# A change to a kernel

A Trainium2 kernel in raw Bass. Each change is traced through the code before it is run; then its result is given, and at the end why.

## The inputs

From the reference program:

~~~python
kernel_name = 'mk_lm_tower_d1_tok_ids1024_r4_8096b7'
~~~

The reference program's inputs, by name, type and shape:

~~~text
x: int32 [32, 128]
L0_tok_emb_W: float32 [256, 64]
L0_tok_emb_b: float32 [256]
L0_tok_Wq: float32 [256, 256]
L0_tok_bq: float32 [256]
L0_tok_Wk: float32 [256, 256]
L0_tok_bk: float32 [256]
L0_tok_Wv: float32 [256, 256]
L0_tok_bv: float32 [256]
L0_tok_Wo: float32 [256, 256]
L0_tok_bo: float32 [256]
L0_attn_Wq: float32 [256, 256]
L0_attn_Wk: float32 [256, 256]
L0_attn_Wv: float32 [256, 256]
L0_attn_Wbeta: float32 [256, 16]
L0_attn_Wg: float32 [256, 256]
L0_attn_Wout: float32 [256, 256]
L0_attn_ln_g: float32 [256]
L0_attn_ln_b: float32 [256]
L0_ffn_gate_w: float32 [32, 256]
L0_ffn_gate_b: float32 [32]
L0_ffn_w1: float32 [32, 257, 1024]
L0_ffn_w2: float32 [32, 1025, 256]
~~~

## The kernel

This version passes the check below. Parts that the changes do not touch are left out, as marked.

~~~python
import concourse.bass as bass
from concourse import mybir
from contextlib import ExitStack
F32 = mybir.dt.float32
I32 = mybir.dt.int32
ALU = mybir.AluOpType
ACT = mybir.ActivationFunctionType
AX = mybir.AxisListType
P = 128
B, T = 32, 128
E, C = 256, 64
H, D = 16, 16
X, HID, TOPK = 32, 1024, 8
KT = E // P
PAIRS = B // 2
HP = H // 2
GB = P // H
QB = P // X
QUADS = B // QB
NPROJ = 4 * E + H
HT = HID // P
EPS = 1e-5
BIG = 1e30
START = 16
class Chain:
    def __init__(self, eng, sem):
        self.eng, self.sem, self.base, self.k, self.i, self.per, self.first = eng, sem, 0, 0, None, 0, 0
# ... lines 28 to 31 left out
    def link(self, ins):
        self.k += 1
        ins.then_inc(self.sem, 1)
        self.eng.wait_ge(self.sem, self.value())
# ... lines 36 to 38 left out
        assert self.k == self.per, (self.k, self.per)
        self.base, self.k, self.i = self.base + (end - self.first) * self.per, 0, None
def tower(nc, a, out):
    with ExitStack() as life:
        sems = {}
        fresh = []
        def sem(name):
            assert name not in sems, name
            sems[name] = life.enter_context(nc.semaphore(name))
            if "chain" not in name:
                fresh.append(sems[name])
            return sems[name]
        def sb(ctx, name, shape, dt=F32, side=None):
            return ctx.enter_context(nc.sbuf_tensor(name, shape, dt, **({"side": side} if side else {})))
        def pb(ctx, name, width):
            return ctx.enter_context(nc.psum_tensor(name, [P, width], F32))
        def start(sp):
            for s in fresh:
                sp.sem_inc(s, START)
            fresh.clear()
        m = {"start": start, "vch": Chain(nc.vector, sem("v_chain")), "pch": Chain(nc.gpsimd, sem("p_chain"))}
        m["rec_out"] = nc.dram_tensor("rec_out", [B, E, T], F32, kind="Internal").ap()
        m["ident"] = sb(life, "ident", [P, P])
        m["mhalf"] = sb(life, "mhalf", [P, PAIRS])
        for name, shape in (("ln_gb", [P, 2, KT]), ("gb", [P, 1])):
            m[name] = sb(life, name, shape)
        pair_tab = sb(life, "pair_tab", [P, PAIRS, 2, E], side="right")
        late = sb(life, "late", [P, QB * HID], side="right")
        misc = sb(life, "misc", [P, HID], side="right")
        m["h_tab"], m["g_tab"] = pair_tab[:, :, 0], pair_tab[:, :, 1]
        m["onehot"] = late[:, 0:PAIRS * T].rearrange("p (r t) -> p r t", t=T)
        m["ao"] = [late[:, PAIRS * T + i * HID:PAIRS * T + (i + 1) * HID].rearrange("p (j k t) -> p j k t", k=KT, t=T)
                   for i in range(2)]
        m["w_out"] = misc[:, 0:KT * E].rearrange("p (k e) -> p k e", k=KT)
        m["gw"] = misc[0:X, KT * E:KT * E + E]
        m["sel"] = misc[:, 768:896].rearrange("p (q c) -> p q c", c=32)
        m["same_half"] = misc[:, 896:1024]
        for name, shape in (("cnt", [P, PAIRS]), ("stats6", [P, PAIRS, 6])):
            m[name] = sb(life, name, shape, side="right")
        held = life.enter_context(ExitStack())
        m["w_all"] = sb(held, "w_all", [P, KT, NPROJ])
        with ExitStack() as front:
            token_attention(nc, a, m, sem, lambda n, s, d=F32: sb(front, n, s, d))
        m["tab"] = sb(held, "tab", [P, PAIRS, 4, E])
        for name, shape in (("newton", [P, 4 * H]), ("norm2", [P, 2, 2 * H]), ("rnorm", [P, 2, 2 * H]),
                            ("sq", [P, 2, 2 * H, D]), ("beta", [P, PAIRS, H])):
            m[name] = sb(held, name, shape)
        with ExitStack() as front:
            recurrent_inputs(nc, a, m, sem, lambda n, s, d=F32: sb(front, n, s, d))
        with ExitStack() as mid:
            recurrence(nc, a, m, sem, lambda n, s, d=F32: sb(mid, n, s, d), lambda n, w: pb(mid, n, w))
        held.close()
        for name, shape in (("h2", [P, B, E]), ("picked", [P, QUADS, T]), ("merged", [P, KT, X, B]),
                            ("zy", [P, 3 * HID]), ("early", [P, 5, QB, HID])):
# ... lines 93 to 102 stand in the diff
            experts(nc, a, m, sem, lambda n, s, d=F32: sb(last, n, s, d), out)
def row_statistics(nc, ch, six, mean, var, tmp, eps):
    nc.vector.tensor_tensor(tmp, six[:, :, 1], six[:, :, 4], ALU.subtract)
    nc.vector.tensor_tensor(mean, six[:, :, 1], six[:, :, 4], ALU.add)
    ch.link(nc.vector.tensor_tensor(var, six[:, :, 2], six[:, :, 5], ALU.add))
    nc.vector.scalar_tensor_tensor(tmp, tmp, 0.25, tmp, ALU.mult, ALU.mult)
    nc.vector.tensor_scalar(mean, mean, 0.5, None, ALU.mult)
    ch.link(nc.vector.tensor_scalar(var, var, 1.0 / E, eps, ALU.mult, ALU.add))
    return nc.vector.tensor_tensor(var, var, tmp, ALU.add)
def inverse_root(nc, ch, x, y, t):
    ch.link(nc.vector.tensor_scalar(t.bitcast(I32), x.bitcast(I32), 1, None, ALU.logical_shift_right))
    ch.link(nc.vector.tensor_scalar(y.bitcast(I32), t.bitcast(I32), -1.0, float(0x5F3759DF), ALU.mult, ALU.add))
    for _ in range(3):
        ch.link(nc.vector.scalar_tensor_tensor(t, y, -0.5, y, ALU.mult, ALU.mult))
        ch.link(nc.vector.tensor_tensor(t, t, x, ALU.mult))
        ch.link(nc.vector.scalar_tensor_tensor(y, t, 1.5, y, ALU.add, ALU.mult))
def bcast_rows(vec, parts=P):
    return vec.partition_broadcast(parts)
def token_attention(nc, a, m, sem, sb):
    ident, onehot, h_tab = m["ident"], m["onehot"], m["h_tab"]
    emb_w = sb("emb_w", [P, KT, C])
    emb_bc = sb("emb_bc", [P, KT])
    w_nat = sb("w_nat", [P, 4, KT, E])
    w_t = sb("w_t", [P, 4, KT, E])
    bqk = sb("bqk", [P, 2, KT])
    bq_s = sb("bq_s", [P, KT])
    bv_b, bo_b = sb("bv_b", [P, E]), sb("bo_b", [P, E])
    tok = sb("tok", [P, PAIRS, T], I32)
    cid = sb("cid", [P, 1])
    col_head = sb("col_head", [P, GB])
    row_half = sb("row_half", [P, 2])
    ident64 = sb("ident64", [P, C])
    cnt, stats6, same_half = m["cnt"], m["stats6"], m["same_half"]
    cnt1, absent = sb("cnt1", [P, PAIRS]), sb("absent", [P, PAIRS])
    log_diag = sb("log_diag", [P, PAIRS, C])
    logc = sb("logc", [P, PAIRS, C])
    emb_t = sb("emb_t", [P, KT, P])
    q_t = sb("q_t", [P, KT, P])
    k_heads = sb("k_heads", [P, KT, GB, C])
    v_tab = sb("v_tab", [P, E])
    v_pair = sb("v_pair", [P, HP, 2, D])
    base = sb("base", [P, E])
    score = sb("score", [P, H, C])
    with ExitStack() as ctx:
        ps = [ctx.enter_context(nc.psum_tensor(f"s_ps{i}", [P, 512], F32)) for i in range(8)]
        block = ctx.enter_context(nc.Block())
        ld_w = [sem(f"ld_w{n}") for n in range(4)]
        ld_e, ld_bq, ld_bv, ld_x = (sem(n) for n in ("ld_e", "ld_bq", "ld_bv", "ld_x"))
        id_ok, bq_ok, masks, w_tp, w_cp = (sem(n) for n in ("id_ok", "bq_ok", "masks", "w_tp", "w_cp"))
        emb_ok, q_mm, q_ok, k_ok = (sem(n) for n in ("emb_ok", "q_mm", "q_ok", "k_ok"))
        s_mm, e_tp, c_dg, c_mm, c1_ok, ln_ok = (sem(n) for n in ("s_mm", "e_tp", "c_dg", "c_mm", "c1_ok", "ln_ok"))
        def weights(eng, n):
            w = ("L0_tok_Wq", "L0_tok_Wk", "L0_tok_Wv", "L0_tok_Wo")[n]
            eng.dma_start(w_nat[:, n], a[w].rearrange("(k p) i -> p k i", p=P)).then_inc(ld_w[n], 16)
        @block.sync
        def _(sp):
            for n in range(2):
                weights(sp, n)
            for s in range(2):
                src = a["x"].rearrange("(s r) t -> s (r t)", s=2)[s]
                sp.dma_start(tok[s * C:(s + 1) * C].rearrange("p r t -> p (r t)"), src.partition_broadcast(C))\
                    .then_inc(ld_x, 16)
            for n in range(2, 4):
                weights(sp, n)
        @block.scalar
        def _(act):
# ... lines 169 to 196 left out
            for k in range(2):
                act.wait_ge(c_mm, START + k + 1)
                nc.scalar.copy(logc[:, k * PAIRS // 2:(k + 1) * PAIRS // 2], ps[6 + k][:].rearrange("p (r c) -> p r c", c=C))
            copy_scores(1)
        @block.gpsimd
        def _(pool):
# ... lines 203 to 222 left out
            nc.gpsimd.tensor_tensor(ident64[:], ident[:, 0:C], ident[:, C:P], ALU.add).then_inc(masks, 1)
# ... lines 224 to 229 left out
        def _(dve):
            ch = m["vch"]
            dve.wait_ge(ld_e, START + 32)
            for k in range(KT):
                for s in range(2):
                    last = nc.vector.tensor_scalar(emb_t[:, k, s * C:(s + 1) * C], emb_w[:, k], emb_bc[:, k:k + 1],
                                                   None, ALU.add)
# ... lines 237 to 243 left out
            def keys(k):
                nc.vector.scalar_tensor_tensor(k_heads[:, k], ps[1][:, k * C:(k + 1) * C].unsqueeze(1)
                                               .broadcast_to([P, GB, C]), bqk[:, 1, k:k + 1],
                                               col_head[:].unsqueeze(2).broadcast_to([P, GB, C]), ALU.add, ALU.mult)\
# ... lines 248 to 252 left out
            ch.link(nc.vector.scalar_tensor_tensor(cnt1[:], absent[:], BIG, cnt1[:], ALU.mult, ALU.add))
            nc.vector.tensor_tensor(log_diag[:], ident64[:].unsqueeze(1).broadcast_to([P, PAIRS, C]),
                                    cnt1[:].unsqueeze(2).broadcast_to([P, PAIRS, C]), ALU.mult).then_inc(c_dg, 1)
# ... lines 256 to 258 left out
            ch.link(nc.vector.tensor_tensor(v_tab[:], ps[5][:, 0:E], bv_b[:], ALU.add))
# ... lines 260 to 262 left out
            ch.link(nc.vector.tensor_tensor(base[:], ps[5][:, E:2 * E], bo_b[:], ALU.add))
        @block.tensor
        def _(pe):
# ... lines 266 to 304 left out
            for k in range(2):
                nc.tensor.matmul(ps[6 + k][:], same_half[:],
                                 log_diag[:, k * PAIRS // 2:(k + 1) * PAIRS // 2].rearrange("p r c -> p (r c)"),
                                 start=True, stop=True).then_inc(c_mm, 1)
            scores(1)
    with ExitStack() as ctx:
# ... lines 311 to 327 left out
        def par(name):
            return [sem(f"{name}{i}") for i in range(2)]
# ... lines 330 to 333 left out
        TURNS = PAIRS // 2
# ... lines 335 to 343 left out
        def run(eng, work, enter=None, leave=None):
            prefix = turns(work)
            next(prefix)
            with eng.Fori(2, TURNS) as t:
# ... lines 348 to 355 left out
        ld_a = sem("ld_a")
        m["ld_a"] = ld_a
        @block.sync
        def _(sp):
            m["start"](sp)
            w_all = m["w_all"]
            for n, w in enumerate(("L0_attn_Wq", "L0_attn_Wk", "L0_attn_Wv", "L0_attn_Wg")):
                sp.dma_start(w_all[:, :, n * E:(n + 1) * E], a[w].rearrange("(k p) o -> p k o", p=P)).then_inc(ld_a, 16)
            sp.dma_start(w_all[:, :, 4 * E:], a["L0_attn_Wbeta"].rearrange("(k p) o -> p k o", p=P)).then_inc(ld_a, 16)
        @block.gpsimd
        def _(pool):
            def logits(i, s):
                pool.wait_ge(ex_ok[s], START + i)
                nc.gpsimd.tensor_tensor(logit[s][:], score[:],
                                        logc[:, bass.ds(2 * i + s, 1)].broadcast_to([P, H, C]), ALU.add)\
                    .then_inc(sc_ok[s], 1)
            def partial_sums(i, s):
# ... lines 373 to 375 left out
                nc.gpsimd.tensor_tensor(half[s][:], p[:, :, 0:C // 2], p[:, :, C // 2:], ALU.add).then_inc(hf_ok[s], 1)
# ... lines 377 to 379 left out
                nc.gpsimd.tensor_tensor(quarter[s][:], half[s][:, :, 0:C // 4], half[s][:, :, C // 4:], ALU.add)\
# ... lines 381 to 498 left out
UNITS = PAIRS * UN
TV = 2 * PAIRS
# ... lines 501 to 503 left out
def recurrent_inputs(nc, a, m, sem, sb):
# ... lines 505 to 507 left out
    wn = sb("wn", [P, PAIRS])
    wm = sb("wm", [P, 2, PAIRS])
    dm = sb("dm", [P, PAIRS])
    ex2 = sb("ex2", [P, PAIRS])
    mean_row, var_row = sb("mean_row", [P, PAIRS]), sb("var_row", [P, PAIRS])
    mean_b = sb("mean_b", [P, PAIRS])
    varb = sb("varb", [P, 2, PAIRS])
    rstd = sb("rstd", [P, 2, PAIRS])
    shift_b = sb("shift_b", [P, PAIRS])
    newton, norm2, rnorm, sq, beta = (m[n] for n in ("newton", "norm2", "rnorm", "sq", "beta"))
    with ExitStack() as ctx:
# ... lines 519 to 523 left out
        ps = [ctx.enter_context(nc.psum_tensor(f"st_ps{i}", [P, 512], F32)) for i in range(2)]
# ... lines 525 to 528 left out
        def par(name):
            return [sem(f"{name}{i}") for i in range(2)]
        w_ok, sum_mm, sh_ok, rd_ok = (sem(n) for n in ("w_ok", "sum_mm", "sh_ok", "rd_ok"))
        x_ok, xt_mm, xt_ok, qk_mm, vg_mm, raw_ok, bt_ok, sg_ok, vg_free = (
            par(n) for n in ("x_ok", "xt_mm", "xt_ok", "qk_mm", "vg_mm", "raw_ok", "bt_ok", "sg_ok", "vg_free"))
        TURNS = PAIRS // 2
        @block.sync
        def _(sp):
            m["start"](sp)
        @block.vector
        def _(dve):
# ... lines 540 to 545 left out
            ch.link(nc.vector.tensor_tensor(dm[:], mean_r, ps[0][:, 0:PAIRS], ALU.subtract))
            ch.link(nc.vector.tensor_tensor(ex2[:], dm[:], dm[:], ALU.mult))
            ch.link(nc.vector.tensor_tensor(ex2[:], ex2[:], var_r, ALU.add))
            nc.vector.tensor_tensor(wm[:, 1], wn[:], ex2[:], ALU.mult).then_inc(w_ok, 1)
            nc.vector.tensor_copy(mean_b[:], ps[0][:, 0:PAIRS])
            dve.wait_ge(sum_mm, START + 2)
            ch.link(nc.vector.tensor_scalar(varb[:, 0], ps[1][:, 0:PAIRS], EPS, None, ALU.add))
            ch.link(nc.vector.scalar_tensor_tensor(varb[:, 1], varb[:, 0], EPS, var_r, ALU.mult, ALU.add))
            flat = [v[:].rearrange("p n r -> p (n r)") for v in (varb, rstd)]
            inverse_root(nc, ch, flat[0], flat[1], newton[:, 0:2 * PAIRS])
            nc.vector.scalar_tensor_tensor(shift_b[:], mean_b[:], -1.0, rstd[:, 0], ALU.mult, ALU.mult)\
                .then_inc(sh_ok, 1)
            def rows(i, s):
# ... lines 559 to 578 left out
            def step(i, ahead=True):
                for s in range(2):
                    values(i, s)
                    if ahead:
                        rows(i + 2, s)
# ... lines 584 to 588 left out
            for i in range(2):
                for s in range(2):
                    rows(i, s)
# ... lines 592 to 633 left out
        def _(pe):
            for n in range(2):
                pe.wait_ge(w_ok, START + n + 1)
                nc.tensor.matmul(ps[n][:, 0:PAIRS], same_half[:], wm[:, n], start=True, stop=True).then_inc(sum_mm, 1)
# ... lines 638 to 692 left out
def recurrence(nc, a, m, sem, sb, pb):
# ... lines 694 to 707 left out
    TURNS = PAIRS // 2
    with ExitStack() as ctx:
        block = ctx.enter_context(nc.Block())
        (k_ok, st_ok, q_mm, q_ok, x_mm, u_mm, a_ok, t_dve, t_pool, t_act, sc_ok, rd_ok, sm_ok, oe_ok) = (
            sem(n) for n in ("rk_ok", "rst_ok", "rq_mm", "rq_ok", "rx_mm", "ru_mm", "ra_ok", "rt_dve", "rt_pool",
                             "rt_act", "rsc_ok", "rrd_ok", "rsm_ok", "roe_ok"))
        o_st = [sem(f"rec_st{k}") for k in range(KT)]
        o_w, o_ld = sem("o_w"), [sem(f"o_ld{i}") for i in range(2)]
        m["o_st"], m["o_w"], m["o_ld"] = o_st, o_w, o_ld
        @block.sync
        def _(sp):
            m["start"](sp)
            dst = rec_out.rearrange("(i b r) (k m j) t -> i r k j m b t", b=2, r=2, k=KT, j=IB)
            def store(i, w):
                v = 4 * i + w
                sp.wait_ge(oe_ok, START + v + 1)
                for ii in range(IB):
                    sp.dma_start(dst[bass.ds(i, 1), w // 2, w % 2, ii].rearrange("o m b t -> (o m) b t"),
                                 osb[w % 2][32 * ii:32 * ii + 32]).then_inc(o_st[w % 2], 16)
            load_output_constants(sp, a, m, o_w)
            for q in range(2):
                for w in range(4):
                    store(q, w)
                for k in range(KT):
                    sp.wait_ge(o_st[k], START + 64 * 2 * (q + 1))
                load_quad(sp, m, q)
# ... lines 734 to 767 left out
        def _(act):
# ... lines 769 to 795 left out
            def mirror(i, n):
                x = Unit(i, n)
                act.wait_ge(t_dve, START + 3 * x.v + 1)
                rows = xtab[x.k][:].rearrange("p i (h j) -> p i h j", j=D)
                nc.scalar.copy(rows[:, D // 2:, :, 0:D // 2],
                               rows[:, 0:D // 2, :, D // 2:].rearrange("p j h i -> p i h j")).then_inc(t_act, 1)
# ... lines 802 to 823 left out
        def _(dve):
# ... lines 825 to 836 left out
            def scan(i, n):
# ... lines 838 to 841 left out
                nc.vector.tensor_tensor_scan(state[n % 4][:], fac[n % 2][:], ps_u[n % 2][:], 0.0, ALU.mult, ALU.add)\
# ... lines 843 to 853 left out
            for s in range(2):
                last = class_rows(nc, ch, m, PAIRS - 2 + s, s)
# ... lines 856 to 860 left out
        def _(pe):
# ... lines 862 to 867 left out
            def expand(dst, col, stationary, pos):
                last = None
                for b in range(2):
                    rows = slice(b * C, (b + 1) * C)
                    last = nc.tensor.matmul(dst[:, b * 512 + col * T:b * 512 + (col + 1) * T], stationary[rows],
                                            pos[rows], start=True, stop=True)
# ... lines 874 to 940 left out
def table_views(m, dst, x, which, half):
    rows = slice(half * D // 2, (half + 1) * D // 2)
    feat = m["tab"][:, bass.ds(x.pair, 1), 2 + which, x.k * P:(x.k + 1) * P].rearrange("p o (h i) -> p i (o h)", i=D)
    return (dst[x.k][:, rows].rearrange("p i (h j) -> p i h j", j=D),
            feat[:, rows].unsqueeze(3).broadcast_to([P, D // 2, HB, D]))
def load_output_constants(eng, a, m, done):
    eng.dma_start(m["w_out"][:], a["L0_attn_Wout"].rearrange("(k p) o -> p k o", p=P)).then_inc(done, 16)
    for n, w in enumerate(("L0_attn_ln_g", "L0_attn_ln_b")):
        eng.dma_start(m["ln_gb"][:, n], a[w].rearrange("(k p) -> p k", p=P), allow_slow_non_contiguous=True)\
            .then_inc(done, 16)
    eng.dma_start(m["gw"][:], a["L0_ffn_gate_w"]).then_inc(done, 16)
    for j in range(QB):
        eng.dma_start(m["gb"][j * X:(j + 1) * X], a["L0_ffn_gate_b"].unsqueeze(1)).then_inc(done, 16)
def load_quad(eng, m, i):
    eng.dma_start(m["ao"][i % 2][:].rearrange("p j k t -> p (j k) t"),
                  m["rec_out"][QB * i:QB * (i + 1)].rearrange("b (k p) t -> p (b k) t", p=P)).then_inc(m["o_ld"][i % 2], 16)
def recurrent_outputs(nc, a, m, sem, sb):
    ident, onehot, h_tab, g_tab, mhalf, ao = m["ident"], m["onehot"], m["h_tab"], m["g_tab"], m["mhalf"], m["ao"]
    h2, picked, merged = m["h2"], m["picked"], m["merged"]
# ... lines 960 to 962 left out
    mv = sb("mv_q", [P, 2, QB, 2])
    ve = sb("ve_q", [P, 2, QB])
    rs = sb("rs_q", [P, 2, QB])
    neg, shift = sb("neg_q", [P, QB]), sb("shift_q", [P, QB])
    idle = sb("idle", [P, TOPK])
    z = m["zy"][:, 0:HID].rearrange("p (j e) -> p j e", e=E)
    y_t = [m["zy"][:, (i + 1) * HID:(i + 2) * HID].rearrange("p (s k q t) -> p s k q t", s=2, k=KT, q=2)
           for i in range(2)]
    x2 = [sb(f"x2_{i}", [P, QB, E]) for i in range(2)]
    x2_t = sb("x2_t", [P, KT, QB, T])
    lg = sb("lg_q", [P, T])
    nmx = sb("nmx", [P, 1])
    den = sb("den", [P, 1])
    rden = sb("rden_q", [P, 1])
    pr = sb("pr", [P, T])
    top8 = sb("top8", [P, TOPK])
    rep = sb("rep", [P, T])
    pm_t = sb("pm_t", [P, P])
    msb = sb("msb", [P, E])
    with ExitStack() as ctx:
        ps_a = ctx.enter_context(nc.psum_tensor("pq_a", [P, QB, E], F32))
        ps_z = ctx.enter_context(nc.psum_tensor("pq_z", [P, KT, QB, T], F32))
        ps_h = ctx.enter_context(nc.psum_tensor("pq_h", [P, 2, 512], F32))
        ps_l = ctx.enter_context(nc.psum_tensor("pq_l", [P, 512], F32))
        ps_m = ctx.enter_context(nc.psum_tensor("pq_m", [P, 512], F32))
        names = ("o_gwt", "o_gwt_ok", "o_at", "o_bn", "o_pow", "o_zn", "o_zt", "o_ev", "o_gt", "o_y", "o_h", "o_hc",
                 "o_bn2", "o_pow2", "o_x", "o_xt", "o_xtok", "o_lg", "o_nm", "o_ex", "o_pm", "o_pt", "o_ptok", "o_mm",
                 "o_mmc", "o_mt", "o_mc")
        (o_gwt, o_gwt_ok, o_at, o_bn, o_pow, o_zn, o_zt, o_ev, o_gt, o_y, o_h, o_hc, o_bn2, o_pow2, o_x, o_xt, o_xtok,
         o_lg, o_nm, o_ex, o_pm, o_pt, o_ptok, o_mm, o_mmc, o_mt, o_mc) = (sem(n) for n in names)
        o_ld, o_w, o_st, wt = m["o_ld"], m["o_w"], m["o_st"], m["wt"]
        pch, ch = m["pch"], m["vch"]
        def each_step(work, end=QUADS + 2):
            for t in range(-3, end):
                work(t, lambda q: 0 <= q < QUADS)
        block = ctx.enter_context(nc.Block())
        @block.sync
        def _(sp):
            m["start"](sp)
            m["last_store"]()
            for k in range(KT):
                sp.wait_ge(o_st[k], START + 64 * PAIRS)
            def load(q):
                sp.wait_ge(o_at, START + q - 1)
                load_quad(sp, m, q)
            for q in range(2, 4):
                load(q)
            for n in range(2):
                wt.load_all(sp, n)
            load(4)
            for n in range(2, 4):
                wt.load_all(sp, n)
            load(5)
# ... lines 1016 to 1027 stand in the diff
            def first_root(q):
                pool.wait_ge(o_bn, START + q + 1)
                pool.wait_ge(o_zn, START + q)
                pch.link(nc.gpsimd.tensor_tensor(rs[:, 0], ve[:, 0], mhalf[:, 0:QB], ALU.pow))
                nc.gpsimd.tensor_tensor(shift[:], neg[:], rs[:, 0], ALU.mult).then_inc(o_pow, 1)
            def second_root(q):
                pool.wait_ge(o_bn2, START + q + 1)
                nc.gpsimd.tensor_tensor(rs[:, 1], ve[:, 1], mhalf[:, 0:QB], ALU.pow).then_inc(o_pow2, 1)
            def work(t, live):
                if live(t):
                    second_root(t)
                if live(t + 3):
                    first_root(t + 3)
            each_step(work)
        @block.scalar
        def _(act):
            def copy_picks(q):
                act.wait_ge(o_pt, START + q + 1)
                nc.scalar.copy(pm_t[:], ps_m[:, 0:P]).then_inc(o_ptok, 1)
            def copy_sums(q):
                act.wait_ge(o_mm, START + q + 1)
                nc.scalar.copy(msb[:], ps_m[:, 0:E]).then_inc(o_mmc, 1)
            def copy_merged(q):
                act.wait_ge(o_mt, START + q + 1)
                nc.scalar.copy(merged[:, :, :, QB * q:QB * (q + 1)],
                               ps_m[:, E:2 * E].rearrange("p (k j x) -> p k x j", k=KT, j=QB)).then_inc(o_mc, 1)
            def copy_x2(q):
                act.wait_ge(o_xt, START + q + 1)
                act.wait_ge(o_lg, START + q)
                nc.scalar.copy(x2_t[:].rearrange("p k j t -> p (k j t)"), ps_z[:].rearrange("p k j t -> p (k j t)"))\
                    .then_inc(o_xtok, 1)
            def normalise(q):
                act.wait_ge(o_pow, START + q + 1)
                act.wait_ge(o_zt, START + q)
                for j in range(QB):
                    last = nc.scalar.activation(z[:, j], ps_a[:, j], ACT.Identity, bias=shift[:, j:j + 1],
                                                scale=rs[:, 0, j:j + 1])
                last.then_inc(o_zn, 1)
            def exponential(q):
                act.wait_ge(o_nm, START + q + 1)
                nc.scalar.activation(pr[:], lg[:], ACT.Exp, bias=nmx[:, 0:1], scale=1.0, accum_out=den[:, 0:1])\
                    .then_inc(o_ex, 1)
            def copy_h2(q):
                act.wait_ge(o_h, START + q + 1)
                nc.scalar.copy(h2[:, QB * q:QB * (q + 1)].rearrange("p j e -> p (j e)"),
                               ps_h[:].rearrange("p s n -> p (s n)")).then_inc(o_hc, 1)
            def scale_rows(q):
                act.wait_ge(o_zt, START + q + 1)
                act.wait_ge(o_h, START + max(q - 1, 0))
                for k in range(KT):
                    last = nc.scalar.activation(y_t[q % 2][:, :, k].rearrange("p s q t -> p s (q t)"),
                                                ps_z[:, k].rearrange("p (s q) t -> p s (q t)", s=2), ACT.Identity,
                                                bias=ln_gb[:, 1, k:k + 1], scale=ln_gb[:, 0, k:k + 1])
                last.then_inc(o_ev, 1)
# ... lines 1082 to 1104 left out
        def _(dve):
# ... lines 1106 to 1112 left out
            def input_statistics(q):
# ... lines 1114 to 1117 left out
                nc.vector.tensor_scalar(ve[:, 0], mv[:, 0, :, 1], EPS, None, ALU.add).then_inc(o_bn, 1)
            def h2_statistics(q):
                dve.wait_ge(o_hc, START + q + 1)
                statistics(h2[:, QB * q:QB * (q + 1)], 1)
                nc.vector.tensor_scalar(ve[:, 1], mv[:, 1, :, 1], EPS, None, ALU.add).then_inc(o_bn2, 1)
            def normalise_h2(q):
                dve.wait_ge(o_pow2, START + q + 1)
                dve.wait_ge(o_mm, START + q - 1)
                for j in range(QB):
                    last = nc.vector.tensor_scalar(x2[q % 2][:, j], h2[:, QB * q + j], mv[:, 1, j, 0:1], rs[:, 1, j:j + 1],
                                                   ALU.subtract, ALU.mult)
                last.then_inc(o_x, 1)
# ... lines 1130 to 1134 left out
            def softmax_input(q):
                dve.wait_ge(o_lg, START + q + 1)
                ch.link(nc.vector.tensor_scalar(lg[:], ps_l[:, 0:T], gb[:, 0:1], None, ALU.add))
                nc.vector.tensor_reduce(nmx[:], lg[:], AX.X, ALU.max, negate=True).then_inc(o_nm, 1)
            def pick(q):
# ... lines 1140 to 1146 left out
                nc.vector.scalar_tensor_tensor(picked[:, q], rep[:], 0.0, pr[:], ALU.is_lt, ALU.mult).then_inc(o_pm, 1)
# ... lines 1148 to 1169 left out
        def _(pe):
# ... lines 1171 to 1189 left out
            def transpose_x2(q):
                pe.wait_ge(o_x, START + q + 1)
# ... lines 1192 to 1196 left out
            def project(q, half):
# ... lines 1198 to 1203 left out
                for s in range(2):
                    rows = slice(s * C, (s + 1) * C)
                    last = nc.tensor.matmul(ps_h[:, s, cols], onehot[rows, 2 * q + half], h_tab[rows, 2 * q + half],
# ... lines 1207 to 1217 left out
            def gates(q):
                pe.wait_ge(o_hc, START + q)
                for k in range(KT):
                    for pp in range(2):
                        for s in range(2):
                            rows = slice(s * C, (s + 1) * C)
                            at = (2 * k + pp) * T
                            last = nc.tensor.matmul(ps_h[:, s, at:at + T], g_tab[rows, 2 * q + pp, k * P:(k + 1) * P],
                                                    onehot[rows, 2 * q + pp], start=True, stop=True)
# ... lines 1227 to 1234 left out
            def transpose_picks(q):
                pe.wait_ge(o_pm, START + q + 1)
                pe.wait_ge(o_mc, START + q)
                nc.tensor.transpose(ps_m[:, 0:P], picked[:, q], ident[:]).then_inc(o_pt, 1)
# ... lines 1239 to 1250 left out
                    transpose_sums(t - 2)
                if live(t + 1):
                    project(t + 1, 0)
                if live(t + 2):
                    transpose_z(t + 2)
                if live(t + 3):
                    transpose_in(t + 3)
                if live(t - 1):
                    transpose_picks(t - 1)
                if live(t + 1):
                    project(t + 1, 1)
            pe.wait_ge(o_w, START + 16 * 8)
            for k in range(KT):
                last = nc.tensor.transpose(ps_l[:, k * X:(k + 1) * X], gw[:, k * P:(k + 1) * P], ident[0:X, 0:X])
            last.then_inc(o_gwt, 1)
            each_step(work, QUADS - 1)
            transpose_x2(QUADS - 2)
            merge(QUADS - 3)
            logits(QUADS - 2)
            transpose_sums(QUADS - 3)
            transpose_x2(QUADS - 1)
            transpose_picks(QUADS - 2)
            logits(QUADS - 1)
            merge(QUADS - 2)
            transpose_sums(QUADS - 2)
            transpose_picks(QUADS - 1)
            merge(QUADS - 1)
            transpose_sums(QUADS - 1)
def expert_halves():
    return [(layer, g, h) for g in range(X // QB) for layer in (1, 2) for h in range(2)]
class Slots:
    def __init__(self, a, blocks, sems):
        self.a, self.blocks, self.sems = a, blocks, sems
        self.order = expert_halves()
        self.at = {key: n for n, key in enumerate(self.order)}
        self.counts = [START] * len(blocks)
        self.landed = {}
    def source(self, n):
        layer, g, h = self.order[n]
        if layer == 1:
            return self.a["L0_ffn_w1"][QB * g:QB * (g + 1), 0:E].rearrange("x (p k) n -> k p x n", k=KT)[h]
        return self.a["L0_ffn_w2"][QB * g:QB * (g + 1), 0:HID].rearrange("x (p h n) e -> h p x (n e)", h=2, n=HT // 2)[h]
    def block(self, n, j, cols):
        j0, ap = next((j0, ap) for j0, ap in reversed(self.blocks[n % len(self.blocks)]) if j0 <= j)
        return ap[:, j - j0, cols]
    def transfer(self, eng, n, j0, j1, cols=slice(0, HID)):
        first, ap = next((f, ap) for f, ap in reversed(self.blocks[n % len(self.blocks)]) if f <= j0)
        return eng.dma_start(ap[:, j0 - first:j1 - first, cols], self.source(n)[:, j0:j1, cols])
    def load(self, eng, n, j0, j1, cols=slice(0, HID)):
        s = n % len(self.blocks)
        self.counts[s] += 16
        self.landed[n] = self.counts[s]
        self.transfer(eng, n, j0, j1, cols).then_inc(self.sems[s], 16)
    def load_all(self, eng, n):
# ... lines 1305 to 1310 stand in the diff
    ident, merged, h2, picked = m["ident"], m["merged"], m["h2"], m["picked"]
    wt, late = m["wt"], m["stored"]
    bias = sb("bias", [2 * X, HID])
    b1, b2 = bias[0:X], bias[X:2 * X, 0:E]
    sel = [sb(f"sel{s}", [2 * X, QB, B]) for s in range(2)]
    hg = sb("hg", [P, HID])
    h_t = sb("h_t", [P, HT, P])
    eo = sb("eo", [P, E])
    at_row, at_expert = sb("at_row", [P, B]), sb("at_expert", [P, X])
    spread = sb("spread", [P, QUADS * P + X])
    oq = late[:, 0:QUADS * E].rearrange("p (q e) -> p q e", e=E)
# ... lines 1322 to 1327 stand in the diff
        ps_1 = ps[:, 4:6].rearrange("p n c -> p (n c)")
        ps_t = ps[:, 4:6].rearrange("p n (h q) -> p (n h) q", q=P)
        ps_2 = ps[:, 6].rearrange("p (s e) -> p s e", e=E)
        ps_p = ps[:, 7, 0:E]
        ps_q = [ps[:, 4 * s:4 * s + 4] for s in range(2)]
        block = ctx.enter_context(nc.Block())
        wbias, wt_done, sel_ok, h1_mm, gl, ht, htok, eo_ok = (
            sem(n) for n in ("wbias", "wt_done", "sel_ok", "h1_mm", "gl", "ht", "htok", "eo_ok"))
        row_ok, sp_mm, pick_mm, rows_mm, f_mm, f_add = (
            sem(n) for n in ("row_ok", "sp_mm", "pick_mm", "rows_mm", "z_mm", "z_add"))
        f_out = [sem(f"z_out{s}") for s in range(2)]
        SPREAD, STRIP, PICKS, SUMS, ROWS = range(START + 1, START + 6)
        dst = out.rearrange("(s q p) t e -> q s t p e", s=2, p=2)
# ... lines 1341 to 1348 stand in the diff
        def _(act):
            def selections(g):
                if g > 1:
                    after(act, 2, g - 2, 1)
                for lo in (0, X):
                    last = nc.scalar.copy(sel[g % 2][lo:lo + X], ident[lo:lo + X, lo + QB * g:lo + QB * (g + 1)]
                                          .unsqueeze(2).broadcast_to([X, QB, B]))
                last.then_inc(sel_ok, 1)
            def hidden(g):
                act.wait_ge(h1_mm, START + g + 1)
                act.wait_ge(ht, START + 2 * g)
                nc.scalar.activation(hg[:], ps_1, ACT.Gelu).then_inc(gl, 1)
            act.dma_start(b1, a["L0_ffn_w1"][:, E]).then_inc(wbias, 16)
            act.dma_start(b2, a["L0_ffn_w2"][:, HID]).then_inc(wbias, 16)
            selections(0)
            selections(1)
            nc.scalar.preload_act_table(ACT.Gelu)
            for g in range(GROUPS):
                hidden(g)
                if g + 2 < GROUPS:
                    selections(g + 2)
            store_rows(act, 1)
        @block.sync
        def _(sp):
            m["start"](sp)
# ... lines 1374 to 1379 stand in the diff
            ch = m["vch"]
            blocks = ident[:].rearrange("p (x b) -> p x b", b=B)
            nc.vector.memset(at_expert[:], 0.0)
            nc.vector.memset(spread[:, QUADS * P:], 0.0)
            ch.link(nc.vector.reduce_sum(at_row[:], blocks.rearrange("p x b -> p b x"), AX.X))
            ch.link(nc.vector.reduce_sum(at_expert[:, X - QB:X], blocks, AX.X))
            nc.vector.tensor_tensor(spread[:, 0:QUADS * P].rearrange("p (q j x) -> p q j x", q=QUADS, j=QB),
                                    at_row[:].rearrange("p (q j) -> p q j", j=QB).unsqueeze(3)
                                    .broadcast_to([P, QUADS, QB, X]),
                                    at_expert[:].unsqueeze(1).unsqueeze(1).broadcast_to([P, QUADS, QB, X]), ALU.mult)\
                .then_inc(row_ok, 1)
            def hidden(g, h):
                dve.wait_ge(ht, START + 2 * g + h + 1)
                half = slice(h * HT // 2, (h + 1) * HT // 2)
                nc.vector.tensor_copy(h_t[:, half], ps_t[:, half]).then_inc(htok, 1)
            def results(g):
                after(dve, 2, g, 1)
                if g > 0:
                    dve.wait_ge(sp_mm, START + g)
                nc.vector.tensor_copy(eo[:], ps_2[:, g % 2]).then_inc(eo_ok, 1)
            for g in range(GROUPS):
                for h in range(2):
                    hidden(g, h)
                if g == GROUPS - 1:
                    dve.wait_ge(sp_mm, START + GROUPS - 1)
                    nc.vector.tensor_copy(oq, ps_s).then_inc(row_ok, 1)
                results(g)
                if g == GROUPS - 3:
                    ch.link(nc.vector.memset(strip, 0.0))
                    nc.vector.tensor_copy(by_row, ident[:].rearrange("p (n j) -> p j n", j=QB))
                    nc.vector.tensor_copy(strip.rearrange("p (x q) -> p q x", q=QUADS)[:, QUADS - 1, 0:QB],
                                          at_row[:, X - QB:X]).then_inc(row_ok, 1)
                    dve.wait_ge(pick_mm, START + 1)
# ... lines 1413 to 1422 stand in the diff
                if g > 0:
                    pe.wait_ge(htok, START + 2 * g)
                for k in range(KT):
                    n_half = wt.at[1, g, k]
                    wt.wait(pe, n_half)
                    for n in range(2):
                        cols = slice(n * 512, (n + 1) * 512)
                        for j in range(QB):
                            last = nc.tensor.matmul(ps_1[j * B:(j + 1) * B, cols], merged[:, k, QB * g + j],
                                                    wt.block(n_half, j, cols), start=k == 0, stop=False,
                                                    skip_group_check=True)
                    last.then_inc(wt_done, 1)
                if g == 0:
                    pe.wait_ge(wbias, START + 32)
                pe.wait_ge(sel_ok, START + g + 1)
                for n in range(2):
                    cols = slice(n * 512, (n + 1) * 512)
                    last = nc.tensor.matmul(ps_1[:, cols], sel[g % 2][0:X].rearrange("x j b -> x (j b)"), b1[:, cols],
                                            start=False, stop=True, skip_group_check=True)
                last.then_inc(h1_mm, 1)
            def transpose_hidden(g):
                pe.wait_ge(gl, START + g + 1)
                for h in range(2):
                    for n in range(h * HT // 2, (h + 1) * HT // 2):
                        last = nc.tensor.transpose(ps_t[:, n], hg[:].rearrange("q (p n) -> q n p", n=HT)[:, n], ident[:])
                    last.then_inc(ht, 1)
            def second_layer(g):
                if g > 1:
                    pe.wait_ge(eo_ok, START + g - 1)
                nc.tensor.matmul(ps_2[:, g % 2], sel[g % 2][X:2 * X].rearrange("x j b -> x (j b)"), b2,
                                 start=True, stop=False, skip_group_check=True)
                for n in range(HT):
                    h, at = divmod(n, HT // 2)
                    n_half = wt.at[2, g, h]
                    if at == 0:
                        wt.wait(pe, n_half)
                        pe.wait_ge(htok, START + 2 * g + h + 1)
                    for j in range(QB):
                        last = nc.tensor.matmul(ps_2[j * B:(j + 1) * B, g % 2], h_t[:, n, j * B:(j + 1) * B],
                                                wt.block(n_half, j, slice(at * E, (at + 1) * E)),
                                                start=False, stop=n == HT - 1, skip_group_check=True)
                    if at == HT // 2 - 1:
                        last.then_inc(wt_done, 1)
            def spread_rows(g):
                pe.wait_ge(row_ok, SPREAD)
                pe.wait_ge(eo_ok, START + g + 1)
                for q in range(QUADS):
                    at = q * P + X - QB * (g + 1)
                    last = nc.tensor.matmul(ps_s[:, q], spread[:, at:at + P], eo[:], start=g == 0 and q % 2 == 0, stop=g == GROUPS - 2,
                                            skip_group_check=True)
                last.then_inc(sp_mm, 1)
            def picks_of_last():
                pe.wait_ge(row_ok, STRIP)
                for q in range(QUADS):
                    at = QUADS - 1 - q
                    for j in range(QB):
                        rows = slice(j * X, (j + 1) * X)
                        last = nc.tensor.matmul(ps_t[rows, q], strip[rows, at:at + X], picked[rows, q],
                                                start=True, stop=True)
                last.then_inc(pick_mm, 1)
                pe.wait_ge(row_ok, PICKS)
            def rows_of_last():
                pe.wait_ge(eo_ok, START + GROUPS)
                for j in range(QB):
# ... lines 1487 to 1502 stand in the diff
                first_layer(g)
                if g > 0:
                    spread_rows(g - 1)
                transpose_hidden(g)
                second_layer(g)
                if g == GROUPS - 3:
                    picks_of_last()
            pe.wait_ge(row_ok, SUMS)
            output_stored(0)
            rows_of_last()
            pe.wait_ge(row_ok, ROWS)
            output_last(0)
            for q in range(1, QUADS):
                output_stored(q)
                output_last(q)
_INS = ["x", "L0_tok_emb_W", "L0_tok_emb_b", "L0_tok_Wq", "L0_tok_bq", "L0_tok_Wk", "L0_tok_bk", "L0_tok_Wv",
        "L0_tok_bv", "L0_tok_Wo", "L0_tok_bo", "L0_attn_Wq", "L0_attn_Wk", "L0_attn_Wv", "L0_attn_Wbeta",
        "L0_attn_Wg", "L0_attn_Wout", "L0_attn_ln_g", "L0_attn_ln_b", "L0_ffn_gate_w", "L0_ffn_gate_b",
        "L0_ffn_w1", "L0_ffn_w2"]
def kernel(**inputs):
    import numpy as _np
    import concourse.bacc as _bacc
    from concourse import mybir as _mybir
    from concourse.bass_utils import run_bass_kernel_spmd as _run
    nc = _bacc.Bacc("TRN2", target_bir_lowering=False, num_devices=1)
    arrays, args = {}, {}
    for name in _INS:
        v = _np.ascontiguousarray(inputs[name])
        arrays[f"in_{name}"] = v
        args[name] = nc.dram_tensor(f"in_{name}", v.shape, _mybir.dt.from_np(v.dtype), kind="ExternalInput").ap()
    out = nc.dram_tensor("out_dram", (B, T, E), _mybir.dt.float32, kind="ExternalOutput").ap()
    tower(nc, args, out)
    r = _run(nc, [arrays], core_ids=[0])
    return r.results[0]["out_dram"]
~~~

## The check

Each version is built for the chip and then run in the instruction-level simulator with its race detector on. The run must end, and the outputs must be finite and agree with the reference within bounds. A version can fail by a data race, a semaphore race, a deadlock, NaN or inf, wrong values, a read of memory that it has not written, or a refusal by the build. The simulator fills memory that was never written with NaN and refuses most reads of bytes that still belong to an earlier tile. The race detector takes semaphore waits and drains, with what follows from them, as order. Queue order serves between TensorE's matmuls and transposes, except in the row-tile case below; on another engine it does not order a compute instruction's write after an earlier compute instruction's read, whatever the distance. It also counts as data races, when nothing orders them, two engines on one PSUM bank and 32-partition quadrant, reads included; two matmuls from different row tiles of one tiling mode into one bank and quadrant; and two Pool instructions in which different Q7 cores both read or both write the same 16 partitions, the cores being counted from each operand's start partition. A wait on an engine's compute instruction covers its earlier compute instructions. Most reads of SBUF or PSUM bytes last written under another tensor's name are refused, padding included.

## Change 1, to the kernel above

~~~diff
--- before.py
+++ after.py
@@ -93,10 +93,15 @@
             m[name] = sb(life, name, shape)
         rows = pair_tab[:].rearrange("p (s j r) w e -> p s j (r w e)", s=2, j=QB)
         blocks = [[(0, m["early"][:, n])] for n in range(5)] + [[(0, rows[:, n])] for n in range(2)]
+        m["kept"] = [m["h2"][:, B // 2 * i:B // 2 * (i + 1)].rearrange("p (j r) e -> p j (r e)", j=QB) for i in range(1)]
+        m["h2_keep"] = [nc.dram_tensor(f"h2_keep{i}", [QB, P, HID], F32, kind="Internal").ap().rearrange("j p n -> p j n")
+                        for i in range(1)]
+        m["h2_st"], m["h2_ld"] = ([sem(f"{w}{i}") for i in range(1)] for w in ("h2_st", "h2_ld"))
+        blocks += [[(0, m["kept"][0])]]
         blocks += [[(0, late[:].rearrange("p (j n) -> p j n", j=QB))],
                    [(0, m["zy"][:].rearrange("p (j n) -> p j n", j=QB - 1)), (QB - 1, misc[:].unsqueeze(1))]]
         m["wt"] = Slots(a, blocks, [sem(f"wt_ld{n}") for n in range(len(blocks))])
-        m["stored"] = pair_tab[:, 0:PAIRS // 2].rearrange("p r w e -> p (r w e)")
+        m["stored"] = m["early"][:, 2].rearrange("p j n -> p (j n)")
         with ExitStack() as mid:
             recurrent_outputs(nc, a, m, sem, lambda n, s, d=F32: sb(mid, n, s, d))
         with ExitStack() as last:
@@ -1016,12 +1021,21 @@
             wt.load_all(sp, 4)
             for q in range(6, QUADS):
                 load(q)
+            def keep_rows(i):
+                sp.wait_ge(o_hc, START + QUADS // 2 * (i + 1))
+                sp.dma_start(m["h2_keep"][i], m["kept"][i]).then_inc(m["h2_st"][i], 16)
+            def load_over_rows(i):
+                sp.wait_ge(o_x, START + QUADS // 2 * (i + 1))
+                sp.wait_ge(m["h2_st"][i], START + 16)
+                wt.load_all(sp, (7, 10)[i])
             sp.wait_ge(o_h, START + QUADS // 2)
             wt.load_all(sp, 5)
+            keep_rows(0)
+            load_over_rows(0)
             for j in range(QB):
                 sp.wait_ge(o_h, START + QUADS // 2 + j + 1)
                 wt.load(sp, 6, j, j + 1)
-            for n in range(7, len(wt.blocks)):
+            for n in (8, 9):
                 wt.load_all(sp, n)
         @block.gpsimd
         def _(pool):
@@ -1305,6 +1319,8 @@
         starts = [f for f, _ in self.blocks[n % len(self.blocks)]] + [QB]
         for j0, j1 in zip(starts, starts[1:]):
             self.load(eng, n, j0, j1)
+    def last_in(self, s):
+        return max(n for n in self.landed if n % len(self.blocks) == s)
     def wait(self, eng, n):
         eng.wait_ge(self.sems[n % len(self.blocks)], self.landed[n])
 def experts(nc, a, m, sem, sb, out):
@@ -1322,6 +1338,7 @@
     last_picks = late[:, QUADS * E:QUADS * (E + T)].rearrange("p (q t) -> p q t", t=T)
     last_rows, by_row, strip = (late[:, lo:lo + n] for lo, n in ((3072, E), (3328, P), (3456, QUADS + X)))
     GROUPS = X // QB
+    FINAL = [(q + QUADS // 2) % QUADS for q in range(QUADS)]
     with ExitStack() as ctx:
         ps = ctx.enter_context(nc.psum_tensor("ps_e", [P, 8, 512], F32))
         ps_s = ps[:, 0:4].rearrange("p n (q e) -> p (n q) e", e=E)
@@ -1341,8 +1358,8 @@
         def after(eng, layer, g, h):
             eng.wait_ge(wt_done, START + wt.at[layer, g, h] + 1)
         def store_rows(eng, s):
-            for q in range(QUADS):
-                eng.wait_ge(f_add, START + q + 1)
+            for n, q in enumerate(FINAL):
+                eng.wait_ge(f_add, START + n + 1)
                 eng.dma_start(dst[q, s], h2[:, QB * q + 2 * s:QB * q + 2 * s + 2]).then_inc(f_out[s], 16)
             eng.wait_ge(f_out[s], START + 16 * QUADS)
         @block.scalar
@@ -1374,6 +1391,9 @@
             for n in range(len(wt.blocks), len(wt.order)):
                 sp.wait_ge(wt_done, START + n - len(wt.blocks) + 1)
                 wt.load_all(sp, n)
+            wt.wait(sp, len(wt.order) - 1)
+            sp.wait_ge(wt_done, START + wt.last_in(7) + 1)
+            sp.dma_start(m["kept"][0], m["h2_keep"][0]).then_inc(m["h2_ld"][0], 16)
             store_rows(sp, 0)
         @block.vector
         def _(dve):
@@ -1413,10 +1433,12 @@
                     nc.vector.tensor_copy(last_picks, ps_t).then_inc(row_ok, 1)
             dve.wait_ge(rows_mm, START + 1)
             nc.vector.tensor_copy(last_rows, ps_p).then_inc(row_ok, 1)
-            for q in range(QUADS):
-                dve.wait_ge(f_mm, START + q + 1)
+            for n, q in enumerate(FINAL):
+                dve.wait_ge(f_mm, START + n + 1)
+                if n == QUADS // 2:
+                    dve.wait_ge(m["h2_ld"][0], START + 16)
                 rows = h2[:, QB * q:QB * (q + 1)]
-                nc.vector.tensor_tensor(rows, ps_q[q % 2][:, :, 0:E], rows, ALU.add).then_inc(f_add, 1)
+                nc.vector.tensor_tensor(rows, ps_q[n % 2][:, :, 0:E], rows, ALU.add).then_inc(f_add, 1)
         @block.tensor
         def _(pe):
             def first_layer(g):
@@ -1487,16 +1509,18 @@
                     last = nc.tensor.matmul(ps_p[j * X:(j + 1) * X], by_row[:, j * X:(j + 1) * X], eo[:],
                                             start=True, stop=True)
                 last.then_inc(rows_mm, 1)
-            def output_stored(q):
-                if q > 1:
-                    pe.wait_ge(f_add, START + q - 1)
+            def output_stored(n):
+                q = FINAL[n]
+                if n > 1:
+                    pe.wait_ge(f_add, START + n - 1)
                 for j in range(QB):
                     rows = slice(j * X, (j + 1) * X)
-                    nc.tensor.matmul(ps_q[q % 2][:, j, 0:E], picked[rows, q], oq[rows, q], start=True, stop=False)
-            def output_last(q):
+                    nc.tensor.matmul(ps_q[n % 2][:, j, 0:E], picked[rows, q], oq[rows, q], start=True, stop=False)
+            def output_last(n):
+                q = FINAL[n]
                 for j in range(QB):
                     rows = slice(j * X, (j + 1) * X)
-                    last = nc.tensor.matmul(ps_q[q % 2][:, j, 0:E], last_picks[rows, q], last_rows[rows],
+                    last = nc.tensor.matmul(ps_q[n % 2][:, j, 0:E], last_picks[rows, q], last_rows[rows],
                                             start=False, stop=True)
                 last.then_inc(f_mm, 1)
             for g in range(GROUPS):
~~~

### Trace

1. The hunks, in order.
   - Setup: a new weight slot `kept[0]` over `h2[:, 0:16]`, a DRAM buffer `h2_keep0`, semaphores `h2_st0` and `h2_ld0`. `blocks` grows from 9 to 10 entries, so there is one more `wt_ld`. `stored` moves from half of `pair_tab` to `early[:, 2]`.
   - Sync queue of `recurrent_outputs`: `keep_rows(0)`, `load_over_rows(0)`, then loads 8 and 9 instead of 7 and 8.
   - `Slots.last_in` is added.
   - `FINAL` is added, and `store_rows` follows it.
   - Sync queue of `experts`: waits, then a reload of `h2_keep0` into `kept[0]`.
   - Vector tail: order by `FINAL`, a wait on `h2_ld`, `ps_q[n % 2]`.
   - Tensor tail: `output_stored(n)` and `output_last(n)` with `q = FINAL[n]`.

2. Shapes. `QB = 4`, `QUADS = 8`, `GROUPS = 8`. `h2[:, 0:16]` with `"p (j r) e -> p j (r e)"`, j=4, gives [128, 4, 1024]. `h2_keep0` is [4, 128, 1024], viewed as [128, 4, 1024]. Both DMAs match in shape and F32, and the last dim is contiguous on each side. A weight half from `source(n)` is [128, 4, 1024] as well: for layer 2, n=7, `h p x (n e)` gives 4·256 = 1024 in the last dim. No SBUF tensor is added or enlarged, so SBUF does not grow. Three semaphores are added; the full count rests partly on left-out lines.

3. Semaphore starts. `h2_st0`, `h2_ld0` and `wt_ld9` are made through `sem` in `tower` and land in `fresh`. The next `m["start"](sp)` is in `recurrent_outputs`, first on sync, so each gets START before any DMA from that queue increments it. `h2_st0` goes 16 to 32 and is waited at START + 16 = 32. `h2_ld0` is the same. Each has one DMA in flight, so the full count means landed, as the Trainium skill says of DMA semaphores.

4. Slot numbering. Slots 0–4 are `early`, 5 and 6 `rows`, 7 `kept`, 8 `late`, 9 `zy` with `misc`. Formerly `range(7, 9)` loaded `late` and `zy` after the `o_h` waits; now `(8, 9)` loads the same two after the same waits, up to START + 8. The printed preloads are 0–3, 4, 5, 7, 6, 8, 9, so all of 0–9 are in `landed`. Load 7 precedes 6 in issue, but they use separate semaphores and per-slot counts, so `landed` is right for both.

5. Does `keep_rows` read finished rows? It waits `o_hc >= START + 4`. `copy_h2(q)` on the scalar engine increments once per q and writes `h2[:, 4q:4q+4]`, so q=0..3 cover rows 0–15. All are written.

6. Does load 7 overwrite rows still needed? It waits `o_x >= START + 4`, which follows `normalise_h2(3)`. The vector readers of rows 0–15 are `h2_statistics` and `normalise_h2`. Each q's statistics precede its normalise through `o_bn2` and `o_pow2`, and a wait on the fourth `o_x` covers earlier vector instructions. It also waits for `h2_st0`, so the saving DMA has finished reading. Later `copy_h2` calls write rows 16–31, disjoint. Is there another reader? `merge` is left out; `dve.wait_ge(o_mm, START + q - 1)` before writing `x2[q % 2]` shows that it consumes `x2`. No printed line of this phase reads `h2` elsewhere.

7. Can the new waits stall sync in a cycle? They come after `load(7)` and the `o_h >= START + 4` wait, so every quad's input is already issued. Reaching `o_x` of q=3 needs `o_pow2` for q=3 and two merges (`START + 2`). Nothing in that chain waits for weight loads 5–9, which only `experts` consumes. Sync resumes, and later quads proceed without it.

8. Refills in `experts`. `range(10, 32)`: n=10 waits `wt_done >= START + 1` (half 0 consumed), n=17 START + 8 (half 7 consumed), n=31 START + 22. Tensor consumption runs in order of n: first layer h=0,1, then second layer h=0,1 per group. Slot 7 thus holds 7, 17, 27. Each overwrite follows its reader's increment.

9. The reload. After the loop `landed` holds 0..31, so `last_in(7)` = 27, and the wait is `wt_done >= START + 28`, after half 27 has been used. `wt.wait(sp, 31)` needs load 31 on slot 1, already issued on this queue, so no cycle arises. The DRAM read follows the `h2_st0` wait made earlier on sync, so the DRAM write-then-read is ordered.

10. `stored` in `early[:, 2]`: does a weight half still lie there? Slot 2 holds 2, 12, 22; 32 does not exist. The first writes, `memset(strip)` and `by_row`, come in the vector loop at g = 5 after `results(5)`, whose `after(dve, 2, 5, 1)` waits for half 23, START + 24. Half 22 is consumed by then and its load is ordered through the tensor engine's wait. The extents run to 3456 + 40 = 3496 of 4096. `oq` and `last_picks` come later. Leaving `stored` in slot 5 would clash with half 25, but it has moved, and the tensor name is `early` for both writer and reader.

11. The tail. `FINAL` = 4,5,6,7,0,1,2,3. At n=0..3 the vector engine adds into rows 16–31, untouched by the slot. At n=4 it waits `h2_ld0 >= 32` before q=0, and this covers q=1..3. For the tensor engine n=2 waits `f_add >= START + 1` before reusing `ps_q[0]`; n=7 waits START + 6, that is, n=5's add. Banks follow n%2 on both engines, so n=0 uses banks 0–3 and n=1 banks 4–7, after ROWS has evacuated bank 7. `picked`, `oq` and `last_picks` take q on both matmuls of a group.

12. Is each `output_last(n)` in the same bank as its stored partner? Both write `ps_q[n % 2][:, j]` with rows j, so one bank keeps one row tile, and the pair accumulates with start then stop.

13. Stores. `store_rows` waits `f_add >= START + n + 1` and stores q = `FINAL[n]`, matching the vector order on both sync and scalar. Sync issues the reload before its stores, and a store of q=0 follows n=4's add, which waited for the reload. No deadlock: n=4's add needs `h2_ld0`, issued once `wt_done` reaches START + 28, which does not depend on the tail.

14. Weighing. No printed line leaves a fault. The riskiest access is the load of half 7 over live `h2` rows, closed by `sp.wait_ge(o_x, START + QUADS // 2 * (i + 1))` together with the `h2_st` wait; its mirror, the reload, is closed by `wt.last_in(7)` and the `h2_ld` wait. The residual doubt is a left-out reader of `h2` and the semaphore total. The forecast is a pass.

Verdict before the run: it passes the check (chance of passing: 88 in 100).

### Result

The version passed the check.

## Why change 1 passed

A near version failed with a data race:

~~~text
RaceCondition: Single-core race (core 0)
WRITE(pair_tab) without proper synchronization with prior op WRITE(pair_tab) that updates wt_ld5 to 64, but this WRITE only waited on wt_ld5 >= 48. The prior op is SDMA packets on HWDGE queue of SP (qSPDynamicHW) engines 0,1,2,3,4,5,6,7,8,9,10,11,12,13,14,15 (#186 on engine 0).
Prior Instruction I-5444 :  SP DMACopy wait:S[wt_done]>=32 out=[dt.float32@pair_tab_set:[[8192, 128], [1024, 4], [1, 1024]]] in=[dt.float32@in_L0_ffn_w1_set+6317056:[[2048, 128], [263168, 4], [1, 1024]]] queue=qSPDynamicHW mode=Copy oob_is_err=True cce_op=AluOpType.bypass single_packet=False ant_dge_precooked=True  update:S[wt_ld5]+=16
[cut]
~~~

From that version to this one (the hunks that bear on the fault; 4 others are left out):

~~~diff
--- before.py
+++ after.py
@@ -94,13 +94,13 @@
         rows = pair_tab[:].rearrange("p (s j r) w e -> p s j (r w e)", s=2, j=QB)
         blocks = [[(0, m["early"][:, n])] for n in range(5)] + [[(0, rows[:, n])] for n in range(2)]
-        blocks += [[(0, late[:].rearrange("p (j n) -> p j n", j=QB))],
-                   [(0, m["zy"][:].rearrange("p (j n) -> p j n", j=QB - 1)), (QB - 1, misc[:].unsqueeze(1))]]
         m["kept"] = [m["h2"][:, B // 2 * i:B // 2 * (i + 1)].rearrange("p (j r) e -> p j (r e)", j=QB) for i in range(1)]
         m["h2_keep"] = [nc.dram_tensor(f"h2_keep{i}", [QB, P, HID], F32, kind="Internal").ap().rearrange("j p n -> p j n")
                         for i in range(1)]
         m["h2_st"], m["h2_ld"] = ([sem(f"{w}{i}") for i in range(1)] for w in ("h2_st", "h2_ld"))
-        blocks += [[(0, kept)] for kept in m["kept"]]
+        blocks += [[(0, m["kept"][0])]]
+        blocks += [[(0, late[:].rearrange("p (j n) -> p j n", j=QB))],
+                   [(0, m["zy"][:].rearrange("p (j n) -> p j n", j=QB - 1)), (QB - 1, misc[:].unsqueeze(1))]]
         m["wt"] = Slots(a, blocks, [sem(f"wt_ld{n}") for n in range(len(blocks))])
-        m["stored"] = pair_tab[:, 0:PAIRS // 2].rearrange("p r w e -> p (r w e)")
+        m["stored"] = m["early"][:, 2].rearrange("p j n -> p (j n)")
         with ExitStack() as mid:
             recurrent_outputs(nc, a, m, sem, lambda n, s, d=F32: sb(mid, n, s, d))
~~~

The risk lies in putting `stored` over a live weight slot. With ten slots, `stored = m["early"][:, 2]` shares slot 2, which holds halves 2, 12 and 22. The first writes to `stored` come at g = 5, after `results(5)`; its `after(dve, 2, g, 1)` waits for half 23, `wt_done >= 40`. Half 22 has been consumed by then, and no half 32 exists.

The near version also had ten slots but left `stored` on `pair_tab[:, 0:PAIRS // 2]`, the bytes of slot 5: halves 5, 15, 25. The printed DMA I-5444 is half 25: its wait 32 is START + 25 - 10 + 1, its source begins at expert 24 with k = 1, and it raises `wt_ld5` from 48 to 64. The later write had seen only 48, which is half 15. The message cuts off that writer's name; it is likely `memset(strip, 0.0)`. Half 25 belongs to g = 6, so at g = 5 nothing had waited for it.

In the kernel before the change, nine slots gave slot 5 halves 5, 14 and 23, and the same wait on half 23 covered the last. The deciding rule comes from code and message: an overwrite needs a wait that covers the slot's last load and its reader.

The trace in hindsight. The forecast was right. Step 10 decided it: it counted slot 2's halves as 2, 12, 22 against the wait for half 23, and said that leaving `stored` in slot 5 "would clash with half 25", which is the load the near run reported. Step 6 rested on left-out lines, since `merge` is not printed, and step 2 on a semaphore total that cannot be formed in full; the pass settles both for the build and simulator. A run on a chip: not run.

To carry over. When a change alters the number of slots in a rotating weight buffer, recompute `n % len(self.blocks)` for every scratch area laid over a slot, and check that the wait before its first write covers that slot's last load and reader.
